# A change to a kernel

A Trainium2 kernel in raw Bass. Each change is traced through the code before it is run; then its result is given, and at the end why.

## The inputs

From the reference program:

~~~python
kernel_name = 'mk_decoder_preln_d4_seqx_r8_9e159d'
~~~

The reference program's inputs, by name, type and shape:

~~~text
x: float32 [8, 256, 128]
ctx_1024: float32 [8, 64, 128]
mask_1xSxS2_if1: int32 [1, 256, 64]
L0_attn_Wq: float32 [128, 128]
L0_attn_Wk: float32 [128, 128]
L0_attn_Wv: float32 [128, 128]
L0_attn_Wo: float32 [128, 128]
L0_attn_norm_w: float32 [16]
L0_xattn_Wq: float32 [128, 128]
L0_xattn_bq: float32 [128]
L0_xattn_Wk: float32 [128, 128]
L0_xattn_bk: float32 [128]
L0_xattn_Wv: float32 [128, 128]
L0_xattn_bv: float32 [128]
L0_xattn_Wo: float32 [128, 128]
L0_xattn_bo: float32 [128]
L0_ffn_weight: float32 [128, 128]
L0_ffn_bias: float32 [128]
L1_attn_W_kv: float32 [128, 32]
L1_attn_g_kv: float32 [32]
L1_attn_W_kdec: float32 [32, 128]
L1_attn_W_vdec: float32 [32, 128]
L1_attn_W_q: float32 [128, 64]
L1_attn_W_qdec: float32 [64, 128]
L1_attn_W_krope: float32 [128, 512]
L1_attn_W_qrope: float32 [64, 512]
L1_attn_W_o: float32 [128, 128]
L1_ffn_centroids: float32 [16, 128]
L1_ffn_expert_biases: float32 [16]
L1_ffn_Wr: float32 [16, 128, 128]
L1_ffn_br: float32 [16, 128]
L1_ffn_Ws: float32 [2, 128, 128]
L1_ffn_bs: float32 [2, 128]
L2_attn_q_proj_weight: float32 [128, 128]
L2_attn_k_proj_weight: float32 [128, 128]
L2_attn_v_proj_weight: float32 [128, 128]
L2_attn_o_proj_weight: float32 [128, 128]
L2_xattn_Wq: float32 [128, 128]
L2_xattn_bq: float32 [128]
L2_xattn_Wk: float32 [128, 128]
L2_xattn_bk: float32 [128]
L2_xattn_Wv: float32 [128, 128]
L2_xattn_bv: float32 [128]
L2_xattn_Wo: float32 [128, 128]
L2_xattn_bo: float32 [128]
L2_ffn_router_w: float32 [64, 128]
L2_ffn_e_bias: float32 [64]
L2_ffn_gate_w: float32 [64, 128, 64]
L2_ffn_up_w: float32 [64, 128, 64]
L2_ffn_down_w: float32 [64, 64, 128]
L2_ffn_sh_gate_w: float32 [128, 256]
L2_ffn_sh_up_w: float32 [128, 256]
L2_ffn_sh_down_w: float32 [256, 128]
L3_attn_wq: float32 [128, 128]
L3_attn_wk: float32 [128, 128]
L3_attn_wv: float32 [128, 128]
L3_attn_wo: float32 [128, 128]
L3_attn_norm1_w: float32 [128]
L3_attn_norm2_w: float32 [128]
L3_attn_w1: float32 [512, 128]
L3_attn_w2: float32 [128, 512]
L3_attn_w3: float32 [512, 128]
L3_xattn_Wq: float32 [128, 128]
L3_xattn_bq: float32 [128]
L3_xattn_Aq: float32 [16, 128]
L3_xattn_Bq: float32 [128, 16]
L3_xattn_Wf: float32 [256, 128]
L3_xattn_bf: float32 [256]
L3_xattn_Af: float32 [16, 128]
L3_xattn_Bf: float32 [256, 16]
L3_xattn_Wp: float32 [128, 128]
L3_xattn_bp: float32 [128]
L3_xattn_Ap: float32 [16, 128]
L3_xattn_Bp: float32 [128, 16]
L3_ffn_Wr: float32 [8, 128]
L3_ffn_W1: float32 [8, 512, 128]
L3_ffn_b1: float32 [8, 512]
L3_ffn_W2: float32 [8, 128, 512]
L3_ffn_b2: float32 [8, 128]
~~~

## The kernel

This version passes the check below. Parts that the changes do not touch are left out, as marked.

~~~python
from contextlib import ExitStack, contextmanager
import numpy as np
import concourse.bass as bass
from concourse import mybir
F32 = mybir.dt.float32
F32R = mybir.dt.float32r
BF16 = mybir.dt.bfloat16
I32 = mybir.dt.int32
ALU = mybir.AluOpType
ACT = mybir.ActivationFunctionType
X = mybir.AxisListType.X
ds = bass.ds
P = 128
B = 8
S = 256
T = S // P
TILES = B * T
C = 64
# ... lines 19 to 22 left out
        self.eng, self.sem, self.turn, self.per_turn, self.n = eng, sem, turn, per_turn, 0
# ... lines 24 to 34 left out
        def sem(what):
            sems.append(own.enter_context(nc.semaphore(f"{name}_{what}")))
            return sems[-1]
        def sb(what, shape, dtype=F32):
            return own.enter_context(nc.sbuf_tensor(f"{name}_{what}", shape, dtype))
# ... lines 40 to 89 left out
def linear_attention(nc, net):
    H, D, G = 8, 16, 2
    J = H // G
# ... lines 93 to 95 left out
    with layer(nc, "l0a") as (sem, sb):
# ... lines 97 to 101 left out
        v1 = sb("v1", [P, T, H, 32])
# ... lines 103 to 110 left out
        cleared = sem("cleared")
        vec, squares_ready, rms_ready = sem("vec"), sem("squares_ready"), sem("rms_ready")
        hT_psum, qkv_psum, s_psum = sem("hT_psum"), sem("qkv_psum"), sem("s_psum")
        o_psum, oTT_psum, onT_psum, y_psum = sem("o_psum"), sem("oTT_psum"), sem("onT_psum"), sem("y_psum")
# ... lines 115 to 119 left out
        v_ps = ps[:, 0, 0:T * P]
# ... lines 121 to 123 left out
        o_ps = ps[:, 6, :]
# ... lines 125 to 127 left out
        with nc.Block() as block:
            @block.gpsimd
            def _(pool):
                pool.memset(qT[:], 0.0).then_inc(cleared, 1)
                pool.memset(v1[:], 0.0).then_inc(cleared, 1)
                pool.wait_ge(cleared, 2)
                pool.memset(v1[:, :, :, D:D + 1], 1.0).then_inc(cleared, 1)
            @block.tensor
            def _(pe):
                pe.wait_ge(net.loaded["L0_attn"], 16)
                pe.wait_ge(net.loaded["consts"], 16)
                with pe.Fori(0, B) as b:
# ... lines 140 to 148 left out
                    for t in range(T):
                        last = pe.matmul(v_ps[:, t * P:(t + 1) * P], hT[:, t * P:(t + 1) * P], w["Wv"], start=True, stop=True)
# ... lines 151 to 160 left out
                    for g in range(G):
                        for k in range(T):
                            for j in range(J):
                                hd = g * J + j
                                if k == 0:
                                    out, rhs = o_ps[32 * j:32 * j + 32, g * S:(g + 1) * S], sT[:, hd, 0:S]
                                else:
                                    out, rhs = o_ps[32 * j:32 * j + 32, g * S + P:(g + 1) * S], sT[:, hd, S:S + P]
                                last = pe.matmul(out, v1[:, k, hd, :], rhs, start=(k == 0), stop=(k == T - 1))
                    last.then_inc(o_psum, 1)
# ... lines 171 to 185 left out
            def _(act):
                act.wait_ge(cleared, 3)
                with act.Fori(0, B) as b:
                    act.wait_ge(hT_psum, b + 1)
                    act.copy(hT[:], hT_ps).then_inc(hT_ready, 1)
                    act.wait_ge(qkv_psum, b + 1)
                    for j in range(J):
                        rows = slice(32 * j, 32 * j + 32)
                        act.copy(qT[rows, :, j, :], q_ps[rows, :].rearrange("p (g s) -> p g s", g=G)).then_inc(q_ready, 1)
                    act.wait_ge(s_psum, 3 * b + 3)
                    act.copy(sT[:, :, P:S], bank_pair(s_bank[2])).then_inc(s_full, 1)
                    act.wait_ge(o_psum, b + 1)
                    act.copy(oT[:], o_ps).then_inc(oT_ready, 1)
# ... lines 199 to 201 left out
                    act.copy(onT[:], onT_ps).then_inc(onT_ready, 1)
            @block.vector
            def _(dve):
# ... lines 205 to 207 left out
                dve.wait_ge(cleared, 3)
                norm_scales(dve, net, norm_step)
                dve.wait_ge(norm_step, NORM_STEPS)
                with dve.Fori(0, B) as b:
# ... lines 212 to 215 left out
                    dve.tensor_copy(v1[:, :, :, 0:D], v_ps.rearrange("p (t h d) -> p t h d", t=T, h=H)).then_inc(kv_ready, 1)
# ... lines 217 to 242 left out
H16, D8 = 16, 8
PAIRS = H16 // 2
SLOT = P // 2
def in_turn(eng, steps):
    def turn(b, behind=True, ahead=True):
        for lead, step in steps:
            if (lead < 0 and not behind) or (lead > 0 and not ahead):
                continue
            step(b + lead)
    for lead, step in steps:
        if lead > 0:
            step(0)
    turn(0, behind=False)
    with eng.Fori(1, B - 1) as b:
        turn(b)
    turn(B - 1, ahead=False)
    for lead, step in steps:
        if lead < 0:
            step(B - 1)
def is_first(b):
    return isinstance(b, int) and b == 0
def split_maxima(dve, b, nmax, nrest, mparts, m_step, m_ready):
    dve.tensor_copy(mparts[:, :, 0:H16], nmax[:]).then_inc(m_ready, 1)
    dve.wait_ge(m_ready, 3 * b + 1)
    dve.tensor_tensor(nrest[:], nmax[:], mparts[:, :, 0:H16], ALU.subtract).then_inc(m_step, 1)
    dve.wait_ge(m_step, b + 1)
    dve.tensor_copy(mparts[:, :, H16:2 * H16], nrest[:]).then_inc(m_ready, 1)
    dve.wait_ge(m_ready, 3 * b + 2)
    dve.tensor_tensor(mparts[:, :, 2 * H16:3 * H16], nrest[:], mparts[:, :, H16:2 * H16], ALU.subtract).then_inc(m_ready, 1)
class SplitProjections:
    dtype = BF16
    expands = 0
    scale = D8 ** -0.5
    K_PARTS, Q_PARTS = ((0, 0, 3), (1, 3, 6), (2, 6, 8)), ((0, 0, 8), (1, 1, 8), (2, 2, 6))
    def __init__(self, net, name, sem, sb, ps):
        self.net, self.w = net, net.weights[name]
        self.name = name
        self.rope = "cos" in self.w
        self.h = sb("h", [P, T, P])
        self.hT = sb("hT", [P, S])
        self.hT_ps = ps[:, 6, 0:S]
        self.v_ps = ps[:, 6, S:S + T * P]
        self.qk_ps = ps[:, 7, :]
        self.qk = sb("qk", [P, 2, T, P])
        self.rot = sb("rot", [P, 2, T, P]) if self.rope else None
        self.rest = sb("rest", [P, 2 * T * P])
        self.part = sb("part", [P, 3, 2, T * P], BF16)
        self.tok = sb("tok", [P, 2, T * H16, SLOT], BF16)
# ... lines 291 to 302 stand in the diff
    def pe_project(self, pe, b):
        pe.wait_ge(self.hT_ready, b + 1)
        for n, w in enumerate(("Wq", "Wk")):
            for t in range(T):
                at = (n * T + t) * P
                last = pe.matmul(self.qk_ps[:, at:at + P], self.hT[:, t * P:(t + 1) * P], self.w[w], start=True, stop=True)
        last.then_inc(self.qk_psum, 1)
    def pe_values(self, pe, b):
        pe.wait_ge(self.hT_ready, b + 1)
        for t in range(T):
            last = pe.matmul(self.v_ps[:, t * P:(t + 1) * P], self.hT[:, t * P:(t + 1) * P], self.w["Wv"], start=True, stop=True)
        last.then_inc(self.v_psum, 1)
# ... lines 315 to 323 stand in the diff
        own = Steps(dve, self.step, b, self.per_turn)
        dve.wait_ge(self.qk_psum, b + 1)
        source = self.qk_ps
        if self.rope:
            qk = self.qk_ps.rearrange("p (n t c) -> p n t c", n=2, t=T)
            for t in range(T):
                own.done(dve.tensor_tensor(self.qk[:, :, t, :], qk[:, :, t, :],
                                           self.w["cos"][:, t * P:(t + 1) * P].unsqueeze(1).to_broadcast([P, 2, P]), ALU.mult))
            swapped = self.qk_ps.rearrange("p (n c e) -> p n c e", n=2, e=2)
            sines = self.w["sin"].rearrange("p (c e) -> p c e", e=2)
            rot = self.rot[:].rearrange("p n t (c e) -> p n (t c) e", e=2)
# ... lines 335 to 352 left out
        for n, places in enumerate((self.Q_PARTS, self.K_PARTS)):
            for i, at, _ in places:
                part = self.part[:, i, n, :].rearrange("p (h d) -> p h d", d=D8)
                slots8 = self.tok[:, n, :, :].rearrange("p h (c d) -> p h c d", d=D8)
# ... lines 357 to 361 left out
                dve.tensor_copy(dst, part.unsqueeze(2).to_broadcast([P, T * H16, reps, D8])).then_inc(self.tok_ready, 1)
    TOK_PARTS = 6
def self_attention(nc, net, name, Projections, finish, finish_steps, before=None):
# ... lines 365 to 367 left out
    with layer(nc, name) as (sem, sb):
        prep = Projections(net, name, sem, sb, ps)
        norm_step, cleared = sem("norm_step"), sem("cleared")
        dt = prep.dtype
        qT = sb("qT", [P, PAIRS, S], dt)
        kT = sb("kT", [P, PAIRS, 2, S], dt)
        v1 = sb("v1", [P, T, H16, 32])
        pT0 = sb("pT0", [P, H16, S])
        pT1 = sb("pT1", [P, H16, P])
        nmax = sb("nmax", [P, T, H16])
        nrest = sb("nrest", [P, T, H16])
# ... lines 379 to 381 left out
        rden = sb("rden", [P, T * H16, 1])
        o = sb("o", [P, T * H16, D8])
# ... lines 384 to 386 left out
        prep.tok_psum = tok_psum
        assert prep.chunks == 2 * (2 if dt == F32 else 1)
        s1_psum, s1_read, m_step, m_ready = sem("s1_psum"), sem("s1_read"), sem("m_step"), sem("m_ready")
        mT_psum, mT_ready, s2_psum, s2_read = sem("mT_psum"), sem("mT_ready"), sem("s2_psum"), sem("s2_read")
        o_psum, oT_ready, oTT_psum, on_ready = sem("o_psum"), sem("oT_ready"), sem("oTT_psum"), sem("on_ready")
# ... lines 392 to 395 left out
        o_ps = ps[:, 4:6, :].rearrange("p a (g s) -> p (a g) s", s=S)
# ... lines 397 to 402 left out
            n, part = i // per, i % per
            pairs = PAIRS // per
            return n, part * pairs, pairs
        with nc.Block() as block:
            @block.gpsimd
            def _(pool):
                pool.memset(kT[:], 0.0).then_inc(cleared, 1)
                pool.memset(v1[:], 0.0).then_inc(cleared, 1)
                pool.memset(mparts[:], 0.0).then_inc(cleared, 1)
                pool.wait_ge(cleared, 3)
# ... lines 413 to 420 stand in the diff
                def last_exponentials(b, i):
                    if not is_first(b):
                        pe.wait_ge(s2_read, 6 * b - 1 + i)
                prep.wait_slot = lambda _, b, i: last_exponentials(b, i)
                def operand_turn(b):
                    pe.wait_ge(prep.tok_ready, prep.TOK_PARTS * (b + 1))
                    for i in range(n_chunks):
                        n, g0, pairs = chunk(i)
                        out = slot(i).rearrange("p a c -> p (a c)").bitcast(dt)
                        if i < 2:
                            if prep.expands:
                                pe.wait_ge(prep.r_read, 4 * b + 2 * i + 2)
                            else:
                                last_exponentials(b, i)
                        else:
                            pe.wait_ge(operands, n_chunks * b + i - 1)
                        for g in range(pairs):
                            for t in range(T):
                                pair = prep.tok[:, n, t * H16 + 2 * (g0 + g):t * H16 + 2 * (g0 + g) + 2, :]
                                last = pe.transpose(out[:, g * S + t * P:g * S + (t + 1) * P],
# ... lines 441 to 446 stand in the diff
                            pe.wait_ge(s1_read, 6 * b + i - 1)
                        for a in range(2):
                            out = slot(i)[:, a, :]
                            if i < 2:
                                for c in range(2):
                                    g = 4 * i + 2 * a + c
                                    pe.matmul(out[:, c * S:(c + 1) * S], qT[:, g, 0:P], kT[:, g, :, 0:P],
                                              start=(c == 0), stop=False)
                                last = pe.matmul(out, ident_bf, net.late_keys[:], start=False, stop=True)
                            else:
                                g = 2 * (i - 2) + a
                                pe.matmul(out, qT[:, g, P:S], kT[:, g, :, :], start=True, stop=False)
# ... lines 459 to 464 stand in the diff
                    prep.pe_values(pe, b)
                def exponent_turn(b):
                    pe.wait_ge(m_ready, 3 * (b + 1))
                    pe.wait_ge(oT_ready, b)
                    for t in range(T):
                        last = pe.transpose(mT_ps[:, t * P:(t + 1) * P], mparts[:, t, :], ident_bf)
                    last.then_inc(mT_psum, 1)
                    pe.wait_ge(mT_ready, b + 1)
                    for i in range(6):
                        if i < 2:
                            pe.wait_ge(s1_read, 6 * b + 5 + i)
                        else:
                            pe.wait_ge(s2_read, 6 * b + i - 1)
                        for a in range(2):
                            out = slot(i)[:, a, :]
                            if i < 4:
                                g = 2 * i + a
                                for j in range(2):
                                    pe.matmul(out[:, j * S:(j + 1) * S], kT[:, g, j, 0:P], qT[:, g, :], start=(j == 0), stop=False)
                                    pe.matmul(out[:, j * S:(j + 1) * S], net.of_head[:, 2 * g + j, :], mT[:], start=False, stop=False)
                                last = pe.matmul(out.rearrange("p (j s) -> p j s", j=2)[:, :, 0:P], ident_bf,
                                                 net.early_queries[:, 0:S].rearrange("p (j s) -> p j s", j=2), start=False, stop=True)
                            else:
                                for c in range(4):
                                    hd = 8 * (i - 4) + 4 * a + c
                                    pe.matmul(out[:, c * P:(c + 1) * P], kT[:, hd // 2, hd % 2, P:S], qT[:, hd // 2, P:S], start=(c == 0), stop=False)
# ... lines 491 to 509 stand in the diff
                        for g in range(4):
                            last = pe.transpose(oTT_ps[:, t, g * P:(g + 1) * P], oT[:, g, t * P:(t + 1) * P], ident)
                    last.then_inc(oTT_psum, 1)
                def final_turn(b):
                    pe.wait_ge(on_ready, b + 1)
                    for t in range(T):
                        last = pe.transpose(onT_ps[:, t * P:(t + 1) * P],
                                            o[:, t * H16:(t + 1) * H16, :].rearrange("p h d -> p (h d)"), ident)
                    last.then_inc(onT_psum, 1)
                    pe.wait_ge(onT_ready, b + 1)
# ... lines 520 to 527 stand in the diff
            def _(act):
                act.wait_ge(cleared, 4)
                def operand_turn(b):
                    for i in range(n_chunks):
                        n, g0, pairs = chunk(i)
                        src = slot(i).rearrange("p a c -> p (a c)").bitcast(dt)[:, 0:pairs * S].rearrange("p (g s) -> p g s", g=pairs)
                        act.wait_ge(tok_psum, n_chunks * b + i + 1)
                        if n == 0:
                            act.copy(qT[:, g0:g0 + pairs, :], src).then_inc(operands, 1)
                        else:
                            act.copy(kT[0:SLOT, g0:g0 + pairs, 0, :], src[0:SLOT])
                            act.copy(kT[SLOT:P, g0:g0 + pairs, 1, :], src[SLOT:P]).then_inc(operands, 1)
                def exponent_turn(b):
                    act.wait_ge(mT_psum, b + 1)
                    act.copy(mT[:], mT_ps).then_inc(mT_ready, 1)
                    for i in range(6):
                        act.wait_ge(s2_psum, 6 * b + i + 1)
                        if i < 4:
                            out, shape = pT0[:, 4 * i:4 * i + 4, :], 2
                        else:
                            out, shape = pT1[:, 8 * (i - 4):8 * (i - 4) + 8, :], 4
                        act.activation(out, slot(i).rearrange("p a (h s) -> p (a h) s", h=shape), ACT.Exp,
                                       scale=prep.scale).then_inc(s2_read, 1)
                def output_turn(b):
                    act.wait_ge(o_psum, b + 1)
                    act.copy(oT[:], o_ps).then_inc(oT_ready, 1)
# ... lines 554 to 561 stand in the diff
            def _(dve):
                dve.wait_ge(net.loaded[name], 16)
                dve.wait_ge(cleared, 4)
                if prep.expands:
                    dve.wait_ge(prep.tok_clear, 2)
                norm_scales(dve, net, norm_step)
                if before:
                    before(dve, prep, sem("before_step"))
                def score_turn(b):
                    for i in range(6):
                        dve.wait_ge(s1_psum, 6 * b + i + 1)
# ... lines 573 to 577 left out
                                          negate=True).then_inc(s1_read, 1)
                    dve.wait_ge(s1_read, 6 * (b + 1))
                    split_maxima(dve, b, nmax, nrest, mparts, m_step, m_ready)
                def rows_turn(b):
                    dve.wait_ge(oTT_psum, b + 1)
                    ov = oTT_ps.rearrange("p t (h e) -> p (t h) e", e=32)
                    dve.reciprocal(rden[:], ov[:, :, D8:D8 + 1]).then_inc(inverted, 1)
                    dve.wait_ge(inverted, b + 1)
                    dve.tensor_tensor(o[:], ov[:, :, 0:D8], rden[:].to_broadcast([P, T * H16, D8]), ALU.mult).then_inc(on_ready, 1)
                def final_turn(b):
                    dve.wait_ge(y_psum, b + 1)
# ... lines 589 to 595 stand in the diff
    self_attention(nc, net, "L2_attn", SplitProjections, residual, RESIDUAL_STEPS)
def residual_biased(own, net, b, y, bias):
    dve = own.eng
    x2 = net.x[:, ds(b * T, T), :]
    own.done(dve.tensor_tensor(x2, x2, y, ALU.add))
    own.settle()
    own.done(dve.tensor_tensor(x2, x2, bias.unsqueeze(1).to_broadcast([P, T, P]), ALU.add))
    own.settle()
    for t in range(T):
        own.done(dve.bn_stats(net.stats[:, ds(b * T + t, 1), :], net.x[:, ds(b * T + t, 1), :]))
def cross_attention(nc, net, name):
    w = net.weights[name]
    lora = "Aq" in w
    scale = D8 ** -0.5
    R = 16
    ident, ident_bf = net.ident, net.ident_bf
    ps = net.psum
    with layer(nc, name) as (sem, sb):
        norm_step, cleared = sem("norm_step"), sem("cleared")
# ... lines 615 to 619 left out
        kb = sb("kb", [P, H16, C])
        vb = sb("vb", [P, PAIRS, 32])
        pT = sb("pT", [P, PAIRS, S])
        nmax, nrest = sb("nmax", [P, T, H16]), sb("nrest", [P, T, H16])
# ... lines 624 to 626 left out
        o = sb("o", [P, T * PAIRS, 2, D8])
        onT = sb("onT", [P, S])
        k_psum, k_ready, v_psum, v_ready = sem("k_psum"), sem("k_ready"), sem("v_psum"), sem("v_ready")
# ... lines 630 to 634 left out
        mT_psum, mT_ready, s2_psum, s2_read = sem("mT_psum"), sem("mT_ready"), sem("s2_psum"), sem("s2_read")
        o_psum, oT_ready, oTT_psum, on_ready = sem("o_psum"), sem("oT_ready"), sem("oTT_psum"), sem("on_ready")
# ... lines 637 to 640 left out
        o_ps = ps[:, 4, :].rearrange("p (g s) -> p g s", s=S)
# ... lines 642 to 646 left out
        with nc.Block() as block:
            @block.gpsimd
            def _(pool):
                pool.memset(vb[:], 0.0).then_inc(cleared, 1)
                pool.memset(mparts[:], 0.0).then_inc(cleared, 1)
                pool.wait_ge(cleared, 2)
                pool.memset(vb[0:C, :, 2 * D8:2 * D8 + 1], 1.0).then_inc(cleared, 1)
                pool.memset(vb[C:P, :, 2 * D8 + 1:2 * D8 + 2], 1.0).then_inc(cleared, 1)
                def keys_turn(b):
                    pool.wait_ge(s2_psum, 2 * b)
                    pool.wait_ge(vb_ready, 2 * b)
                    pool.tensor_tensor(kb[:], kT[:, ds(b * C, C)].unsqueeze(1).to_broadcast([P, H16, C]),
                                       net.head_rows.unsqueeze(2).to_broadcast([P, H16, C]), ALU.mult).then_inc(kb_ready, 1)
                def values_turn(b):
                    pool.wait_ge(o_psum, b)
                    pool.wait_ge(kb_ready, b + 1)
                    for j in range(2):
                        pool.wait_ge(vb_ready, 2 * b + j)
                        rows = slice(C * j, C * j + C)
                        pool.tensor_copy(vb[rows, :, D8 * j:D8 * j + D8],
                                         v[rows, ds(b, 1), :].rearrange("p a (g j d) -> p (a g) j d", j=2, d=D8)[:, :, j, :]).then_inc(vb_ready, 1)
                pool.wait_ge(k_ready, 1)
                pool.wait_ge(v_ready, B)
                in_turn(pool, [(0, values_turn), (1, keys_turn)])
            @block.tensor
            def _(pe):
# ... lines 673 to 680 left out
                for b in range(B):
                    if b >= 2:
                        pe.wait_ge(v_ready, b - 1)
# ... lines 684 to 703 left out
                def score_turn(b):
                    pe.wait_ge(q_ready, b + 1)
                    pe.wait_ge(kb_ready, b + 1)
                    pe.wait_ge(s2_read, 2 * b)
# ... lines 708 to 714 left out
                def exponent_turn(b):
# ... lines 716 to 732 left out
                def output_turn(b):
                    pe.wait_ge(s2_read, 2 * (b + 1))
                    pe.wait_ge(vb_ready, 2 * (b + 1))
                    for g in range(PAIRS):
                        j = g % 4
                        last = pe.matmul(o_ps[32 * j:32 * j + 32, g // 4, :], vb[:, g, :], pT[:, g, :], start=True, stop=True)
                    last.then_inc(o_psum, 1)
# ... lines 740 to 762 left out
                in_turn(pe, [(0, score_turn), (-1, output_turn), (0, exponent_turn), (-1, rows_turn),
                             (1, input_turn), (-1, final_turn), (1, query_turn)])
            @block.scalar
            def _(act):
                act.wait_ge(net.loaded[name], 16)
                act.wait_ge(cleared, 4)
                if lora:
# ... lines 770 to 772 left out
                    for j in range(2):
                        last = act.copy(net.low2[:, :, j * C:(j + 1) * C], low[:].rearrange("p (b c) -> p b c", c=C))
# ... lines 775 to 777 left out
                def input_turn(b):
                    act.wait_ge(hT_psum, b + 1)
                    act.copy(hT[:], hT_ps).then_inc(hT_ready, 1)
# ... lines 781 to 786 left out
                def exponent_turn(b):
                    act.wait_ge(mT_psum, b + 1)
                    act.copy(mT[:], mT_ps).then_inc(mT_ready, 1)
                    for i in range(2):
                        act.wait_ge(s2_psum, 2 * b + i + 1)
                        act.activation(pT[:, 4 * i:4 * i + 4, :], slot(i).rearrange("p a (c s) -> p (a c) s", c=2), ACT.Exp,
                                       scale=scale).then_inc(s2_read, 1)
                def output_turn(b):
                    act.wait_ge(o_psum, b + 1)
                    act.copy(oT[:], o_ps).then_inc(oT_ready, 1)
                def final_turn(b):
                    act.wait_ge(onT_psum, b + 1)
                    act.copy(onT[:], onT_ps).then_inc(onT_ready, 1)
# ... lines 800 to 802 left out
                in_turn(act, [(-1, output_turn), (0, exponent_turn), (1, input_turn), (-1, final_turn), (1, query_turn)])
            @block.vector
            def _(dve):
                dve.wait_ge(net.loaded[name], 16)
                dve.wait_ge(cleared, 4)
                norm_scales(dve, net, norm_step)
                for b in range(B):
                    dve.wait_ge(v_psum, b + 1)
                    dve.tensor_tensor(v[:, b, :], ps[:, 3 + b % 2, 0:P], w["bv"], ALU.add).then_inc(v_ready, 1)
                def input_turn(b):
                    normalise(dve, net, b, h, h_ready)
                def score_turn(b):
# ... lines 815 to 820 left out
                def rows_turn(b):
                    dve.wait_ge(oTT_psum, b + 1)
                    ov = oTT_ps.rearrange("p (g e) -> p g e", e=32)
                    dve.reciprocal(rden[:], ov[:, :, 2 * D8:2 * D8 + 2]).then_inc(inverted, 1)
                    dve.wait_ge(inverted, b + 1)
                    dve.tensor_tensor(o[:], ov[:, :, 0:2 * D8].rearrange("p g (j d) -> p g j d", j=2),
                                      rden[:].unsqueeze(3).to_broadcast([P, T * PAIRS, 2, D8]), ALU.mult).then_inc(on_ready, 1)
# ... lines 828 to 832 left out
                in_turn(dve, [(0, score_turn), (1, input_turn), (-1, rows_turn), (-1, final_turn)])
# ... lines 834 to 965 left out
def mixture(nc, net, name, E=0, take=0, groups=0, normed=None, M=1, kind="gated", shared=0, rows=None):
# ... lines 967 to 974 left out
    with layer(nc, name) as (sem, sb):
# ... lines 976 to 994 left out
        with nc.Block() as block:
# ... lines 996 to 1002 left out
            def _(pool):
# ... lines 1004 to 1010 left out
                with pool.Fori(0, B) as b:
# ... lines 1012 to 1019 left out
            def _(pe):
# ... lines 1021 to 1039 left out
                in_turn(pe, [(1, rows_turn)] + [(0, weights_turn)] * bool(E))
            @block.scalar
            def _(act):
                def rows_turn(b):
# ... lines 1044 to 1047 left out
                    act.copy(hT[:], hT_ps).then_inc(hT_ready, 1)
                    if E:
                        router.scalar(act, b, logits)
                def weights_turn(b):
                    act.wait_ge(wT_psum, b + 1)
                    act.copy(wT[:, ds(b * S, S)], wT_ps).then_inc(wT_ready, 1)
                in_turn(act, [(1, rows_turn)] + [(0, weights_turn)] * bool(E))
            @block.vector
            def _(dve):
# ... lines 1057 to 1074 left out
                in_turn(dve, [(1, rows_turn)] + [(0, weights_turn)] * bool(E))
# ... lines 1076 to 1112 left out
        def turns(body):
            body(0, True, False)
            if TURNS > 2:
                with body.eng.Fori(1, TURNS - 1) as i:
                    body(i, False, False)
            body(TURNS - 1, False, True)
        with nc.Block() as block:
            if E:
                @block.sync
                def _(sp):
# ... lines 1123 to 1131 left out
                    with sp.Fori(0, TURNS - 1) as i:
# ... lines 1133 to 1220 left out
            def high_split(eng, copy):
                def split_next(i, k):
                    eng.wait_ge(wt_loaded[k], 16 * (i + 1))
                    if not (is_first(i) and k == 0):
                        eng.wait_ge(down_done, fixed + (i * 2 + k - 1) * group_steps)
                    copy(wt_high[k][:], wt[k][:, 0:M * unit]).then_inc(wt_split[k], 1)
# ... lines 1227 to 1234 left out
            def _(act):
                def high(s, c):
                    act.wait_ge(hidden_ready, s + 1)
                    act.copy(hid_high[:, c, :], hidden[:, c, :]).then_inc(hid_high_ready, 1)
# ... lines 1239 to 1251 left out
                if split:
                    all_steps(act, gated_step if gated else gelu_step, (), high_split(act, act.copy) if E else None, close)
            @block.vector
            def _(dve):
# ... lines 1256 to 1286 left out
                elif kind == "gelu":
# ... lines 1288 to 1317 left out
        with nc.Block() as block:
# ... lines 1319 to 1326 left out
            def _(act):
                for c in range(CHUNKS):
                    if kind == "linear":
                        act.activation(yT[:, c, :], ps[:, c, :], ACT.Identity, bias=shared_bias[:]).then_inc(yT_ready, 1)
                    else:
                        act.copy(yT[:, c, :], ps[:, c, :]).then_inc(yT_ready, 1)
# ... lines 1333 to 1349 left out
def whole_cross(nc, net, name):
# ... lines 1351 to 1355 left out
    with layer(nc, name) as (sem, sb):
# ... lines 1357 to 1368 left out
        k_psum, k_ready, v_psum, v_ready, mask_ready = sem("k_psum"), sem("k_ready"), sem("v_psum"), sem("v_ready"), sem("mask_ready")
# ... lines 1370 to 1372 left out
        o_psum, oT_ready, y_psum, tail_step = sem("o_psum"), sem("oT_ready"), sem("y_psum"), sem("tail_step")
        tail_steps = RESIDUAL_STEPS + (1 if projected else 0)
        hT_ps, q_ps, s_ps = ps[:, 0, 0:S], ps[:, 1, 0:S], ps[:, 2, 0:T * C]
        pT_ps, o_ps, y_ps = ps[0:C, 3, 0:S], ps[:, 4, 0:S], ps[:, 5, 0:T * P]
        last_use = o_psum if projected else y_psum
        with nc.Block() as block:
            @block.gpsimd
            def _(pool):
                if projected:
                    pool.wait_ge(v_ready, B)
                with pool.Fori(0, B) as b:
# ... lines 1384 to 1386 left out
            def _(pe):
                if projected:
                    pe.wait_ge(net.loaded[name], 16)
                    pe.matmul(ps[:, 6, :], w["Wk"], net.ctxT[:], start=True, stop=True).then_inc(k_psum, 1)
                    for b in range(B):
                        if b >= 2:
                            pe.wait_ge(v_ready, b - 1)
                        pe.matmul(ps[0:C, 3 + b % 2, 0:P], net.ctxT[:, b * C:(b + 1) * C], w["Wv"], start=True, stop=True).then_inc(v_psum, 1)
                    pe.wait_ge(v_ready, B)
# ... lines 1396 to 1405 left out
                def score_turn(b):
# ... lines 1407 to 1415 left out
                def output_turn(b):
                    pe.wait_ge(pT_ready, b + 1)
                    pe.wait_ge(vb_ready, b + 1)
                    pe.wait_ge(tail_step, tail_steps * b)
                    if projected:
                        pe.matmul(o_ps, vb[:], pT[:], start=True, stop=True).then_inc(o_psum, 1)
                    else:
                        for t in range(T):
                            last = pe.matmul(y_ps[:, t * P:(t + 1) * P], pT[:, t * P:(t + 1) * P], vb[:], start=True, stop=True)
                        last.then_inc(y_psum, 1)
# ... lines 1426 to 1431 left out
                in_turn(pe, [(0, score_turn), (-1, probs_turn), (1, input_turn), (-1, output_turn), (1, query_turn), (-1, final_turn)])
            @block.scalar
            def _(act):
# ... lines 1435 to 1438 left out
                def input_turn(b):
                    act.wait_ge(hT_psum, b + 1)
                    act.wait_ge(s_psum, b)
                    act.copy(hT[:], hT_ps).then_inc(hT_ready, 1)
# ... lines 1443 to 1446 left out
                def score_turn(b):
# ... lines 1448 to 1450 left out
                def probs_turn(b):
                    act.wait_ge(pT_psum, b + 1)
                    act.copy(pT[:], pT_ps).then_inc(pT_ready, 1)
                def final_turn(b):
                    if projected:
                        act.wait_ge(o_psum, b + 1)
                        act.copy(oT[:], o_ps).then_inc(oT_ready, 1)
                in_turn(act, [(-1, probs_turn), (1, input_turn), (-1, final_turn), (1, query_turn), (0, score_turn)])
            @block.vector
            def _(dve):
                norm_scales(dve, net, norm_step)
                if projected:
# ... lines 1463 to 1467 left out
                    for b in range(B):
                        dve.wait_ge(v_psum, b + 1)
                        dve.tensor_tensor(v[:, b, :], ps[0:C, 3 + b % 2, 0:P], w["bv"][0:C], ALU.add).then_inc(v_ready, 1)
# ... lines 1471 to 1473 left out
                def score_turn(b):
# ... lines 1475 to 1501 left out
                in_turn(dve, [(0, score_turn), (1, input_turn), (-1, final_turn), (0, normed_turn)])
# ... lines 1503 to 1517 left out
def quantised_linear(nc, net):
# ... lines 1519 to 1522 left out
    with layer(nc, "L0_ffn") as (sem, sb):
# ... lines 1524 to 1538 left out
        with nc.Block() as block:
# ... lines 1540 to 1544 left out
            def _(pe):
                with pe.Fori(0, B) as b:
# ... lines 1547 to 1555 left out
            def _(act):
                with act.Fori(0, B) as b:
                    act.wait_ge(hqT_psum, b + 1)
                    act.copy(hqT[:], hqT_ps).then_inc(hqT_ready, 1)
            @block.vector
            def _(dve):
                norm_scales(dve, net, norm_step)
                with dve.Fori(0, TILES) as n:
# ... lines 1564 to 1586 left out
                with dve.Fori(0, B) as b:
# ... lines 1588 to 1598 left out
class LowRankProjections:
    dtype = F32
    expands = 1
    Q_RANK, KV_RANK, ROPE = 64, 32, 32
    scale = (D8 + ROPE) ** -0.5
# ... lines 1604 to 1606 left out
    def __init__(self, net, name, sem, sb, ps):
        self.net, self.w, self.ps = net, net.weights[name], ps
        R = self.Q_RANK + self.KV_RANK
        self.R = R
        self.h, self.hT, self.cT = sb("h", [P, T, P]), sb("hT", [P, S]), sb("cT", [P, S])
        self.c = sb("c", [P, T, P])
        self.sq, self.ms, self.root, self.tmp = sb("sq", [P, T, self.KV_RANK]), sb("ms", [P, T]), sb("root", [P, T]), sb("tmp", [P, T])
        self.tok = sb("tok", [P, 2, T * H16, SLOT])
        self.rot = sb("rot", [P, 2, T, H16, self.ROPE])
        self.hT_ps, self.v_ps = ps[:, 6, 0:S], ps[:, 6, S:S + T * P]
        self.c_ps = ps[:, 6, S:2 * S].rearrange("p (t c) -> p t c", t=T)
        self.cT_ps, self.qk_ps = ps[:, 6, 0:S], ps[:, 7, :]
        self.h_ready, self.hT_psum, self.hT_ready = sem("h_ready"), sem("hT_psum"), sem("hT_ready")
# ... lines 1620 to 1625 stand in the diff
        pool.memset(self.tok[:], 0.0).then_inc(self.tok_clear, 1)
        pool.memset(self.c[:], 0.0).then_inc(self.tok_clear, 1)
    def pool_add(self, pool, b):
        for t in range(T):
            pool.wait_ge(self.rotated, T * b + t + 1)
            for n in range(2):
                part = self.tok[:, n, t * H16:(t + 1) * H16, D8:D8 + self.ROPE]
# ... lines 1633 to 1639 stand in the diff
    def pe_project(self, pe, b):
        pe.wait_ge(self.hT_ready, b + 1)
        for t in range(T):
            last = pe.matmul(self.c_ps[:, t, 0:self.R], self.hT[:, t * P:(t + 1) * P], self.w["Wlow"], start=True, stop=True)
        last.then_inc(self.c_psum, 1)
    def pe_expand(self, pe, b):
        pe.wait_ge(self.c_ready, 2 * (b + 1))
        for t in range(T):
            last = pe.transpose(self.cT_ps[:, t * P:(t + 1) * P], self.c[:, t, :], self.net.ident)
        last.then_inc(self.cT_psum, 1)
        pe.wait_ge(self.cT_ready, b + 1)
# ... lines 1651 to 1656 left out
            self.wait_slot(pe, b, t)
            pe.matmul(self.ps[:, 2 * t, :], self.cT[:, t * P:(t + 1) * P], self.w["Wq_rope"], start=True, stop=True)
            pe.matmul(self.ps[:, 2 * t + 1, :], self.hT[:, t * P:(t + 1) * P], self.w["Wk_rope"], start=True, stop=True).then_inc(self.r_psum, 1)
    def pe_values(self, pe, b):
        for t in range(T):
            last = pe.matmul(self.v_ps[:, t * P:(t + 1) * P], self.cT[:, t * P:(t + 1) * P], self.w["Wv"], start=True, stop=True)
        last.then_inc(self.v_psum, 1)
    def act_input(self, act, b):
        act.wait_ge(self.hT_psum, b + 1)
        act.wait_ge(self.r_psum, T * b)
        act.copy(self.hT[:], self.hT_ps).then_inc(self.hT_ready, 1)
# ... lines 1668 to 1676 stand in the diff
        own = Steps(dve, self.step, b, 4 + ROOT_STEPS)
        kv = self.c[:, :, self.Q_RANK:self.R]
        dve.wait_ge(self.c_psum, b + 1)
        own.done(dve.tensor_copy(self.c[:, :, 0:self.R], self.c_ps[:, :, 0:self.R]))
        own.settle()
        own.done(dve.tensor_tensor(self.sq[:], kv, kv, ALU.mult))
        own.settle()
        own.done(dve.tensor_reduce(self.ms[:], self.sq[:], X, ALU.add))
        own.settle()
        own.done(dve.tensor_scalar(self.ms[:], self.ms[:], 1.0 / self.KV_RANK, self.EPS, ALU.mult, ALU.add))
# ... lines 1687 to 1691 left out
    def dve_expand(self, dve, b):
# ... lines 1693 to 1695 left out
        dve.tensor_copy(self.tok[:, :, :, 0:D8], self.qk_ps.rearrange("p (n h d) -> p n h d", n=2, d=D8)).then_inc(self.qk_read, 1)
        for t in range(T):
# ... lines 1698 to 1701 left out
            for n in range(2):
                dve.tensor_tensor(self.tok[:, n, t * H16:(t + 1) * H16, D8:D8 + self.ROPE], raw[:, n],
                                  cos.unsqueeze(1).to_broadcast([P, H16, self.ROPE]), ALU.mult).then_inc(self.qk_read, 1)
            if t == 0:
                dve.wait_ge(self.tok_ready, self.TOK_PARTS * b)
            for to, source in ((0, half), (half, 0)):
                last = dve.tensor_tensor(self.rot[:, :, t, :, to:to + half], raw[:, :, :, source:source + half],
                                         sin[:, to:to + half].unsqueeze(1).unsqueeze(1).to_broadcast([P, 2, H16, half]), ALU.mult)
# ... lines 1710 to 1715 left out
class NormedProjections(SplitProjections):
# ... lines 1717 to 1733 left out
    def dve_input(self, dve, b):
        normalise(dve, self.net, b, self.plain, self.plain_step)
        dve.wait_ge(self.plain_step, T * (b + 1))
        for t in range(T):
            dve.scalar_tensor_tensor(self.h[:, t, :], self.plain[:, t, :], self.net.root2[:, ds(b * T + t, 1)], self.w["norm1_w"],
                                     ALU.mult, ALU.mult).then_inc(self.h_ready, 1)
# ... lines 1740 to 1781 left out
def l3_attention(nc, net):
    self_attention(nc, net, "L3_attn", NormedProjections, kept_rows, KEPT_STEPS,
                   before=lambda dve, prep, sem: prep.before(dve, sem))
# ... lines 1785 to 1791 left out
def prologue(nc, net, held):
# ... lines 1793 to 1805 left out
    with layer(nc, "prologue") as (sem, sb):
        moments, made, ctx_loaded, ctx_psum, ctx_ready = sem("moments"), sem("made"), sem("ctx_loaded"), sem("ctx_psum"), sem("ctx_ready")
        with nc.Block() as block:
# ... lines 1809 to 1832 left out
            def _(act):
                act.wait_ge(ctx_psum, 1)
                act.copy(net.ctxT[:], net.psum[:, 0, :]).then_inc(ctx_ready, 1)
                act.wait_ge(ctx_ready, 1)
                for j in range(2):
                    act.copy(net.ctxT2[:, :, j * C:(j + 1) * C], net.ctxT[:].rearrange("p (b c) -> p b c", c=C)).then_inc(ctx_ready, 1)
            @block.vector
            def _(dve):
                dve.wait_ge(net.loaded["x"], 32)
                with dve.Fori(0, TILES) as n:
# ... lines 1843 to 1976 left out
def expert_layouts(a, name):
    if name == "L1_ffn":
        return a["L1_ffn_Wr"].transpose(2, 0, 1)
    if name == "L2_ffn":
        E, D, H = a["L2_ffn_gate_w"].shape
# ... lines 1982 to 2021 left out
~~~

## The check

Each version is built for the chip and then run in the instruction-level simulator with its race detector on. The run must end, and the outputs must be finite and agree with the reference within bounds. A version can fail by a data race, a semaphore race, a deadlock, NaN or inf, wrong values, a read of memory that it has not written, or a refusal by the build. The simulator fills memory that was never written with NaN and refuses most reads of bytes that still belong to an earlier tile.

## Change 1, to the kernel above

~~~diff
--- before.py
+++ after.py
@@ -291,12 +291,13 @@
         self.h_ready, self.hT_psum, self.hT_ready = sem("h_ready"), sem("hT_psum"), sem("hT_ready")
         self.wait_slot = None
         self.qk_psum, self.v_psum, self.v_ready = sem("qk_psum"), sem("v_psum"), sem("v_ready")
+        self.v, self.v_taken = sb("v", [P, T * P]), sem("v_taken")
         self.step, self.tok_ready = sem("prep_step"), sem("tok_ready")
         self.per_turn = 4 + (T + 3 if self.rope else 0)
         self.tok_psum, self.chunks = None, 2
     def pe_input(self, pe, b):
         pe.wait_ge(self.h_ready, T * (b + 1))
-        pe.wait_ge(self.v_ready, b)
+        pe.wait_ge(self.v_taken, b)
         for t in range(T):
             last = pe.transpose(self.hT_ps[:, t * P:(t + 1) * P], self.h[:, t, :], self.net.ident)
         last.then_inc(self.hT_psum, 1)
@@ -315,9 +316,10 @@
     def act_input(self, act, b):
         act.wait_ge(self.hT_psum, b + 1)
         act.copy(self.hT[:], self.hT_ps).then_inc(self.hT_ready, 1)
-    def act_values(self, act, b, v1):
+    def act_values(self, act, b):
         act.wait_ge(self.v_psum, b + 1)
-        act.copy(v1[:, :, :, 0:D8], self.v_ps.rearrange("p (t h d) -> p t h d", t=T, h=H16)).then_inc(self.v_ready, 1)
+        act.wait_ge(self.v_ready, b)
+        act.copy(self.v[:], self.v_ps).then_inc(self.v_taken, 1)
     def dve_input(self, dve, b):
         normalise(dve, self.net, b, self.h, self.h_ready)
     def dve_split(self, dve, b):
@@ -413,8 +415,13 @@
                 pool.memset(v1[:, :, :, D8:D8 + 1], 1.0).then_inc(cleared, 1)
                 if prep.expands:
                     prep.pool_clear(pool)
-                    with pool.Fori(0, B) as b:
+                with pool.Fori(0, B) as b:
+                    if prep.expands:
                         prep.pool_add(pool, b)
+                    pool.wait_ge(cleared, 4)
+                    pool.wait_ge(prep.v_taken, b + 1)
+                    pool.wait_ge(o_psum, b)
+                    pool.tensor_copy(v1[:, :, :, 0:D8], prep.v[:].rearrange("p (t h d) -> p t h d", t=T, h=H16)).then_inc(prep.v_ready, 1)
             @block.tensor
             def _(pe):
                 pe.wait_ge(net.loaded[name], 16)
@@ -441,6 +448,7 @@
                                                     pair.rearrange("p h c -> p (h c)"), ident if dt == F32 else ident_bf)
                         last.then_inc(tok_psum, 1)
                 def score_turn(b):
+                    last_batch = isinstance(b, int) and b == B - 1
                     pe.wait_ge(operands, n_chunks * (b + 1))
                     for i in range(6):
                         if i >= 2:
@@ -459,6 +467,14 @@
                                 last = pe.matmul(out.rearrange("p (j s) -> p j s", j=2)[:, :, P:S], ident_bf,
                                                  net.late_keys[:, 0:S].rearrange("p (j s) -> p j s", j=2), start=False, stop=True)
                         last.then_inc(s1_psum, 1)
+                        if i == 1:
+                            value_turn(b)
+                        elif i >= 2 and not is_first(b):
+                            output_group(b - 1, i - 2)
+                        if not last_batch and i == 3:
+                            prep.pe_input(pe, b + 1)
+                        if not last_batch and i == 5:
+                            prep.pe_project(pe, b + 1)
                 def value_turn(b):
                     if not is_first(b):
                         pe.wait_ge(tail_step, finish_steps * (b - 1))
@@ -491,19 +507,24 @@
                                     pe.matmul(out[:, c * P:(c + 1) * P], net.of_head[:, hd, :], mT[:, P:S], start=False, stop=False)
                                 last = pe.matmul(out, ident_bf, net.early_queries[:], start=False, stop=True)
                         last.then_inc(s2_psum, 1)
-                def output_turn(b):
-                    pe.wait_ge(s2_read, 6 * (b + 1))
-                    pe.wait_ge(prep.v_ready, b + 1)
-                    for g in range(4):
-                        for k in range(T):
-                            for j in range(4):
-                                hd = 4 * g + j
-                                if k == 0:
-                                    out, rhs = o_ps[32 * j:32 * j + 32, g, :], pT0[:, hd, :]
-                                else:
-                                    out, rhs = o_ps[32 * j:32 * j + 32, g, P:S], pT1[:, hd, :]
-                                last = pe.matmul(out, v1[:, k, hd, :], rhs, start=(k == 0), stop=(k == T - 1))
-                    last.then_inc(o_psum, 1)
+                def output_group(b, g):
+                    if g == 0:
+                        pe.wait_ge(s2_read, 6 * (b + 1))
+                        pe.wait_ge(prep.v_ready, b + 1)
+                    for k in range(T):
+                        for j in range(4):
+                            hd = 4 * g + j
+                            if k == 0:
+                                out, rhs = o_ps[32 * j:32 * j + 32, g, :], pT0[:, hd, :]
+                            else:
+                                out, rhs = o_ps[32 * j:32 * j + 32, g, P:S], pT1[:, hd, :]
+                            last = pe.matmul(out, v1[:, k, hd, :], rhs, start=(k == 0), stop=(k == T - 1))
+                    if g == 3:
+                        last.then_inc(o_psum, 1)
+                def last_output_turn(b):
+                    if isinstance(b, int) and b == B - 1:
+                        for g in range(4):
+                            output_group(b, g)
                 def rows_turn(b):
                     pe.wait_ge(oT_ready, b + 1)
                     for t in range(T):
@@ -520,8 +541,9 @@
                     for t in range(T):
                         last = pe.matmul(y_ps[:, t * P:(t + 1) * P], onT[:, t * P:(t + 1) * P], w["Wo"], start=True, stop=True)
                     last.then_inc(y_psum, 1)
-                in_turn(pe, [(0, score_turn), (-1, output_turn), (0, value_turn),
-                             (1, lambda b: prep.pe_input(pe, b)), (1, lambda b: prep.pe_project(pe, b)), (0, exponent_turn),
+                prep.pe_input(pe, 0)
+                prep.pe_project(pe, 0)
+                in_turn(pe, [(0, score_turn), (-1, last_output_turn), (0, exponent_turn),
                              (-1, rows_turn)] + [(1, lambda b: prep.pe_expand(pe, b))] * prep.expands
                              + [(1, operand_turn), (-1, final_turn)])
             @block.scalar
@@ -554,8 +576,8 @@
                 def final_turn(b):
                     act.wait_ge(onT_psum, b + 1)
                     act.copy(onT[:], onT_ps).then_inc(onT_ready, 1)
-                in_turn(act, [(-1, output_turn), (0, lambda b: prep.act_values(act, b, v1)),
-                              (1, lambda b: prep.act_input(act, b)), (0, exponent_turn)]
+                in_turn(act, [(0, lambda b: prep.act_values(act, b)),
+                              (1, lambda b: prep.act_input(act, b)), (-1, output_turn), (0, exponent_turn)]
                              + [(1, lambda b: prep.act_expand(act, b))] * prep.expands
                              + [(1, operand_turn), (-1, final_turn)])
             @block.vector
@@ -589,7 +611,7 @@
                     own = Steps(dve, tail_step, b, finish_steps)
                     finish(own, net, b, y_ps.rearrange("p (t d) -> p t d", t=T))
                     own.close()
-                in_turn(dve, [(0, score_turn), (1, lambda b: prep.dve_input(dve, b)),
+                in_turn(dve, [(1, lambda b: prep.dve_input(dve, b)), (0, score_turn),
                               (1, lambda b: prep.dve_split(dve, b)), (-1, rows_turn)]
                              + [(1, lambda b: prep.dve_expand(dve, b))] * prep.expands + [(-1, final_turn)])
 def l2_attention(nc, net):
@@ -1620,6 +1642,7 @@
         self.c_psum, self.c_ready, self.cT_psum, self.cT_ready = sem("c_psum"), sem("c_ready"), sem("cT_psum"), sem("cT_ready")
         self.qk_psum, self.r_psum, self.r_read, self.rotated = sem("qk_psum"), sem("r_psum"), sem("r_read"), sem("rotated")
         self.v_psum, self.v_ready, self.step = sem("v_psum"), sem("v_ready"), sem("prep_step")
+        self.v, self.v_taken = sb("v", [P, T * P]), sem("v_taken")
         self.tok_ready, self.tok_clear, self.qk_read = sem("tok_ready"), sem("tok_clear"), sem("qk_read")
         self.tok_psum = None
     def pool_clear(self, pool):
@@ -1633,7 +1656,7 @@
                 pool.tensor_tensor(part, part, self.rot[:, n, t, :, :], ALU.add).then_inc(self.tok_ready, 1)
     def pe_input(self, pe, b):
         pe.wait_ge(self.h_ready, T * (b + 1))
-        pe.wait_ge(self.v_ready, b)
+        pe.wait_ge(self.v_taken, b)
         for t in range(T):
             last = pe.transpose(self.hT_ps[:, t * P:(t + 1) * P], self.h[:, t, :], self.net.ident)
         last.then_inc(self.hT_psum, 1)
@@ -1668,9 +1691,10 @@
     def act_expand(self, act, b):
         act.wait_ge(self.cT_psum, b + 1)
         act.copy(self.cT[:], self.cT_ps).then_inc(self.cT_ready, 1)
-    def act_values(self, act, b, v1):
+    def act_values(self, act, b):
         act.wait_ge(self.v_psum, b + 1)
-        act.copy(v1[:, :, :, 0:D8], self.v_ps.rearrange("p (t h d) -> p t h d", t=T, h=H16)).then_inc(self.v_ready, 1)
+        act.wait_ge(self.v_ready, b)
+        act.copy(self.v[:], self.v_ps).then_inc(self.v_taken, 1)
     def dve_input(self, dve, b):
         normalise(dve, self.net, b, self.h, self.h_ready)
     def dve_split(self, dve, b):
~~~

### Trace

1. The diff, hunk by hunk.
 - `SplitProjections` and `LowRankProjections`: new SBUF `v` [128, 256] F32 (1 KiB per partition) and semaphore `v_taken`. `pe_input` waits on `v_taken` instead of `v_ready`.
 - `act_values`: copies `v_ps` (bank 6) to `v`, waits `v_ready >= b`, increments `v_taken`.
 - Pool: a Fori over B for both kinds. It copies `v` into `v1` and increments `v_ready`.
 - PE `score_turn`: `value_turn(b)` at i=1, `output_group(b-1, i-2)` at i=2..5, `pe_input(b+1)` at i=3, `pe_project(b+1)` at i=5.
 - PE output: `output_turn` becomes `output_group` plus `last_output_turn`. The turn list is changed to match, with explicit `pe_input(pe, 0)` and `pe_project(pe, 0)`.
 - ACT order: values, input(b+1), output(b-1), exponent. DVE order: `dve_input(b+1)` before `score_turn(b)`.

2. Which batches get emitted? PE: input(0), project(0), then expand(0) where present and operand(0).
 - Turn 0: `score_turn(0)` does value(0) at i=1, no output because `is_first(0)`, then input(1) and project(1).
 - Fori b=1..6: `is_first` is false on a register, so `output_group(b-1, 0..3)` runs for batches 0..5; input and project run for 2..7. `last_output_turn(b-1)` sees no int and emits nothing.
 - Turn 7: `last_batch` is true, so no input(8). Outputs of batch 6 run; `last_output_turn(6)` fails `b == B - 1`.
 - Tail: `last_output_turn(7)` emits four groups, then rows(7) and final(7).
 
 Each batch is projected, valued and output exactly once. `value_turn` and `output_group` are defined later in the function but called only from `in_turn`, so the names resolve.

3. Can the value chain deadlock?
 - At b=0: PE value(0) sets `v_psum`=1. ACT passes `v_ready >= 0` and sets `v_taken`=1. Pool waits `v_taken >= 1`, `o_psum >= 0`, and sets `v_ready`=1. PE at i=3 passes `v_taken >= 1` and `h_ready >= 4`.
 - At b=3: ACT needs `v_ready >= 3`, which is the Pool copy of batch 2. That copy needs `o_psum >= 2`, the output of batch 1, issued in `score_turn(2)`. PE output_group(2,0) needs `v_ready >= 3`, the same copy. Pool's copy of batch 3 needs `o_psum >= 3`, produced by group 3 at i=5 of this turn.
 - PE's wait at i=3 is `v_taken >= 4`, which needs ACT and not that Pool copy.
 - At b=7: Pool waits `v_taken >= 8`, `o_psum >= 7`; both come in turn 7. The tail output waits `v_ready >= 8`.
 
 No cycle here.

4. Does the DVE move close a loop with PE? PE at i=3 of `score_turn(b)` needs `h_ready >= 2(b+2)`. DVE issues `dve_input(b+1)` before `score_turn(b)`, so the rows do not wait on the scores. What precedes it on DVE is `final_turn(b-2)`, whose `y_psum >= b-1` comes from PE's previous turn. `dve_split(b+1)` waits for the project at i=5, after the last `s1_psum` increment, and `score_turn(b)` on DVE precedes it. In the old order this input would have blocked; the hoist removes that.

5. Does ACT's new order match PE? act_input(b+1) needs `hT_psum >= b+2`, from i=3. ACT then waits `o_psum >= b` for output(b-1), from i=5. PE's project at i=5 needs `hT_ready >= b+2`, which ACT gives before its output step. With the low-rank class, `r_psum >= T * (b+1)` was met by expand(b) in the previous turn. `exponent_turn(b)` on PE waits `oT_ready >= b`, given by ACT without needing anything later from PE. The two queues agree.

6. Is `h` overwritten while PE transposes it? `dve_input(b+1)` used to follow `score_turn(b)`. Now a guard ahead of it is `dve_split(b)`, which waits `qk_psum >= b+1` (or `c_psum`). That increment sits on a matmul issued after input(b)'s transposes, and the Trainium skill's TensorE page says matmuls complete in program order. The same wait also puts `plain`'s readers, which increment `h_ready`, before its next write in `NormedProjections`.

7. `v` and `v1`. `v` is rewritten by ACT only after `v_ready >= b`, meaning Pool has read batch b-1. `v1` is rewritten by Pool after `o_psum >= b`, an increment on the last output matmul of batch b-1. PE reads `v1` after `v_ready >= b+1`. The ones column and zeros come from the memsets, and `cleared >= 4` holds before the first copy. Pool touches SBUF only; `v` to `v1` is partition for partition with three free dimensions. Group g=0 alone waits; groups 1..3 follow on the same queue.

8. `hT`: ACT overwrites it after `hT_psum >= b+2`, on a transpose later than value(b) at i=1. The low-rank class reads `cT` for values; that is rewritten only in expand(b+1), after value(b).

9. PSUM banks. Bank 6: value(b) writes the upper half, ACT reads it, and PE returns to bank 6 at input(b+1) only after `v_taken >= b+1`. ACT's read of `hT_ps` ends before project, by `hT_ready`. Bank 7: project(b+1) follows the wait `s1_read >= 6b+4`, which DVE gives after `dve_split(b)`. Banks 4 and 5: outputs of b-1 now begin at i=2. ACT's read of batch b-2's output was waited for by `oT_ready >= b-1` in the previous exponent turn.
 - The placements of `oTT_ps`, `onT_ps`, `y_ps` and `mT_ps` are in left-out lines. Their reads for b-2 are nevertheless complete: `on_ready >= b-1` and `onT_ready >= b-1` were waited for in final(b-2), `mT_ready` in exponent(b-1), and `tail_step >= finish_steps * (b-1)` in value(b) at i=1, which precedes the first output group.

10. Could interleaving break accumulation? A score group closes before the output group, in banks 0..3 by the slots' use. Within one output group the k=0 start precedes its k=1 matmuls in each quadrant, and the next g in the same bank starts afterwards. The Trainium skill's PSUM page says a start clears bits and not data, so finished groups stay intact. `pT0` and `pT1` of b-1 are read in `score_turn(b)`; ACT overwrites them only after `s2_psum >= 6b+1`, later on PE.

11. Low-rank Pool order: pool_add(b), then the copy of b, then pool_add(b+1). The copy of b needs PE score(b) finished, and pool_add(b+1) feeds operand(b+1), later in the turn. The order is consistent. In the tail, ACT's read of `v_ps` for batch 7 precedes its `mT_ready` increment, which PE waits for before its final turns.

12. Weighing. No cycle, unordered access or missing batch was found. One more semaphore and 1 KiB are small growth, and the unseen totals cannot be formed. The riskiest new access is Pool's write of `v1` against PE's output reads, closed by `pool.wait_ge(o_psum, b)`; next is the hoisted write of `h`, closed by `dve.wait_ge(self.qk_psum, b + 1)`. The remaining doubt is the hidden overrides in `NormedProjections` and the hidden bank map. The forecast is a pass.

Verdict before the run: it passes the check (chance of passing: 85 in 100).

### Result

The version passed the check.

## Why change 1 passed

A near version failed with a data race:

~~~text
RaceCondition: Single-core race (core 0)
WRITE(L1_attn_v1) without proper synchronization with prior op READ(L1_attn_v1) which is PE instruction #648, but this WRITE is only synchronized with PE instructions through #643.
Prior Instruction I-1397 :  PE Matmult wait:S[L1_attn_v_ready]>=R[PE_PE_in_turn_fori_1357_i_snap_1360] out=[dt.float32@psum_set+2048:[[4096, 32], [1, 256]]] in=[dt.float32@L1_attn_pT0_set:[[4096, 128], [1, 256]], dt.float32@L1_attn_v1_set:[[1024, 128], [1, 32]]] start_tensor_calc=True stop_tensor_calc=False tile_size=(128, 32) tile_position=(0, 0)  layer=L1_attn
[cut]
~~~

From that version to this one (the hunks that bear on the fault; 3 others are left out):

~~~diff
--- before.py
+++ after.py
@@ -297,5 +298,5 @@
     def pe_input(self, pe, b):
         pe.wait_ge(self.h_ready, T * (b + 1))
-        pe.wait_ge(self.v_ready, b)
+        pe.wait_ge(self.v_taken, b)
         for t in range(T):
             last = pe.transpose(self.hT_ps[:, t * P:(t + 1) * P], self.h[:, t, :], self.net.ident)
@@ -316,7 +317,8 @@
         act.wait_ge(self.hT_psum, b + 1)
         act.copy(self.hT[:], self.hT_ps).then_inc(self.hT_ready, 1)
-    def act_values(self, act, b, v1):
+    def act_values(self, act, b):
         act.wait_ge(self.v_psum, b + 1)
-        act.copy(v1[:, :, :, 0:D8], self.v_ps.rearrange("p (t h d) -> p t h d", t=T, h=H16)).then_inc(self.v_ready, 1)
+        act.wait_ge(self.v_ready, b)
+        act.copy(self.v[:], self.v_ps).then_inc(self.v_taken, 1)
     def dve_input(self, dve, b):
         normalise(dve, self.net, b, self.h, self.h_ready)
@@ -414,6 +416,11 @@
                 if prep.expands:
                     prep.pool_clear(pool)
-                    with pool.Fori(0, B) as b:
+                with pool.Fori(0, B) as b:
+                    if prep.expands:
                         prep.pool_add(pool, b)
+                    pool.wait_ge(cleared, 4)
+                    pool.wait_ge(prep.v_taken, b + 1)
+                    pool.wait_ge(o_psum, b)
+                    pool.tensor_copy(v1[:, :, :, 0:D8], prep.v[:].rearrange("p (t h d) -> p t h d", t=T, h=H16)).then_inc(prep.v_ready, 1)
             @block.tensor
             def _(pe):
@@ -1649,5 +1657,5 @@
     def pe_input(self, pe, b):
         pe.wait_ge(self.h_ready, T * (b + 1))
-        pe.wait_ge(self.v_ready, b)
+        pe.wait_ge(self.v_taken, b)
         for t in range(T):
             last = pe.transpose(self.hT_ps[:, t * P:(t + 1) * P], self.h[:, t, :], self.net.ident)
@@ -1684,7 +1692,8 @@
         act.wait_ge(self.cT_psum, b + 1)
         act.copy(self.cT[:], self.cT_ps).then_inc(self.cT_ready, 1)
-    def act_values(self, act, b, v1):
+    def act_values(self, act, b):
         act.wait_ge(self.v_psum, b + 1)
-        act.copy(v1[:, :, :, 0:D8], self.v_ps.rearrange("p (t h d) -> p t h d", t=T, h=H16)).then_inc(self.v_ready, 1)
+        act.wait_ge(self.v_ready, b)
+        act.copy(self.v[:], self.v_ps).then_inc(self.v_taken, 1)
     def dve_input(self, dve, b):
         normalise(dve, self.net, b, self.h, self.h_ready)
~~~

The easiest place to break is the rewrite of `v1`. `score_turn(b)` runs `value_turn(b)` at i=1, but the reads of `v1` for batch b-1 come later, in `output_group(b - 1, i - 2)` at i=2 to 5. So `v_psum >= b+1` no longer shows that those reads are done.

In the near version ACT's `act_values` wrote `v1` directly after that one wait. The message reports a write of `L1_attn_v1` ordered with PE only through #643, against a read by PE #648. That matmul waits on `L1_attn_v_ready`, takes `pT0` and has `tile_position=(0, 0)`, so it is likely the first matmul of group 0. The writer is not named; it is likely ACT's copy.

Here ACT fills `v`, and Pool copies `v` into `v1` only after `pool.wait_ge(o_psum, b)`. That increment sits on the last matmul of group 3 for batch b-1, and the TensorE page states that matmuls complete in program order. `act.wait_ge(self.v_ready, b)` protects `v` itself.

`pe_input` had to move to `v_taken`: `v_ready >= b+1` at i=3 would need the `o_psum` increment of i=5 on the same queue (not run).

In the kernel before, `output_turn` of b-1 stood ahead of `value_turn` of b on PE, so `v_psum` implied those reads were over. The deciding rule comes from the code, and the message confirms it.

On a chip. No chip run of this version is shown, and a pass in the simulator leaves that open.

The trace in hindsight. The forecast was right. Step 7 decided it: Pool rewrites `v1` "after `o_psum >= b`", which is exactly the ordering that the near version lacked. Step 3 supports it by showing that PE's wait on `v_taken` at i=3 needs ACT and not Pool's copy of the same batch. Step 9 left the placements of `oTT_ps`, `onT_ps`, `y_ps` and `mT_ps` open, and step 10's "banks 0..3 by the slots' use" rests on left-out lines. The pass settles those doubts, and the hidden overrides in `NormedProjections`, for the simulator only.

To carry over. When a consumer's reads are moved behind the next batch's producer on one queue, check that the rewrite of the shared buffer is behind a wait that covers those reads, directly or through another engine's wait, such as one on the consumer's own completion semaphore, or on that of a matmul later than those reads on that queue. Then check that no earlier wait on that queue depends on it.
